# A change to a kernel

A Trainium2 kernel in Tile for eight cores. Each change is traced through the code before it is run; then its result is given, and at the end why.

## The inputs

From the reference program:

~~~python
kernel_name = 'mk_sandwich_d1_jaxref_r4_d23767'
_drawn_inputs = setup_float32
def setup_float32(seed: int=0):
    np.random.seed(seed)
    _w = jnp.asarray
    def _L0_attn_setup():
        import jax, jax.numpy as jnp
        import numpy as np
        def log_g(x):
            return jnp.where(x >= 0, jnp.log(jax.nn.relu(x) + 0.5), -jax.nn.softplus(-x))
        key = jax.random.key(0)
        k1, k2, k3 = jax.random.split(key, 3)
        B, S, D = (4, 1024, 512)
        D_INNER = int(D * 1.5)
        x = jax.random.normal(k1, (B, S, D), dtype=jnp.float32)
        w_hg = jax.random.normal(k2, (D, 2 * D_INNER), dtype=jnp.float32) * D ** (-0.5)
        w_out = jax.random.normal(k3, (D_INNER, D), dtype=jnp.float32) * D_INNER ** (-0.5)
        return {'x': x, 'w_hg': w_hg, 'w_out': w_out}
    _L0_attn_in = _L0_attn_setup()
    def _L0_ffn_setup():
        import jax, jax.numpy as jnp
        import numpy as np
        NUM_EXPERTS = 8
        TOP_K = 2
        EMB = 512
        MLP = 1024
        B, S = (4, 256)
        key = jax.random.key(0)
        ks = jax.random.split(key, 5)
        scale_x = 1.0
        return {'x': jax.random.normal(ks[0], (B, S, EMB), dtype=jnp.float32), 'gate_kernel': jax.random.normal(ks[1], (EMB, NUM_EXPERTS), dtype=jnp.float32) / np.sqrt(EMB), 'w0_kernel': jax.random.normal(ks[2], (NUM_EXPERTS, EMB, MLP), dtype=jnp.float32) / np.sqrt(EMB), 'w1_kernel': jax.random.normal(ks[3], (NUM_EXPERTS, EMB, MLP), dtype=jnp.float32) / np.sqrt(EMB), 'wo_kernel': jax.random.normal(ks[4], (NUM_EXPERTS, MLP, EMB), dtype=jnp.float32) / np.sqrt(MLP)}
    _L0_ffn_in = _L0_ffn_setup()
    _d = {'L0_attn_x': _L0_attn_in['x'], 'L0_attn_w_hg': _L0_attn_in['w_hg'], 'L0_attn_w_out': _L0_attn_in['w_out'], 'L0_ffn_gate_kernel': _L0_ffn_in['gate_kernel'], 'L0_ffn_w0_kernel': _L0_ffn_in['w0_kernel'], 'L0_ffn_w1_kernel': _L0_ffn_in['w1_kernel'], 'L0_ffn_wo_kernel': _L0_ffn_in['wo_kernel']}
    _x0 = _d['L0_attn_x']
    _d['L0_attn_x'] = jax.random.normal(jax.random.fold_in(jax.random.key(0), 1), (2, 1024, 512), dtype=_x0.dtype)
    del _x0
    return _d
def setup_float32(seed=0):
    import zlib
    import numpy as np
    out = dict(_drawn_inputs(seed))
    spreads = {}
    factors = {}
    for name, (base, spread) in spreads.items():
        noise = np.random.default_rng([zlib.crc32(name.encode()), seed]).standard_normal(out[name].shape)
        drawn = base * np.exp(spread * noise) if base else spread * noise
        out[name] = jnp.asarray(drawn.astype(out[name].dtype))
    for name, factor in factors.items():
        out[name] = (out[name] * factor).astype(out[name].dtype)
    return out
def setup_inputs():
    return {k: jnp.asarray(v).astype(jnp.bfloat16) for k, v in setup_float32(0).items()}
~~~

## The kernel

This version passes the check below. Lines that stand in the diff are not repeated here, as marked.

~~~python
# ... lines 1 to 6 stand in the diff
I32 = mybir.dt.int32
# ... lines 8 to 272 stand in the diff
~~~

## The check

Each version is built for the chip and then run in the instruction-level simulator with its race detector on. The run must end, and the outputs must be finite and agree with the reference within bounds. A version can fail by a data race, a semaphore race, a deadlock, NaN or inf, wrong values, a read of memory that it has not written, or a refusal by the build. The simulator fills memory that was never written with NaN and refuses most reads of bytes that still belong to an earlier tile. Tile gives a tile its slot at its first write; tiles of one tag take their slots in the order in which the code first writes them, while other ready work may be reordered; a deadlock over slots is found when the kernel is built.

## Change 1, to the kernel above

~~~diff
--- before.py
+++ after.py
@@ -1,6 +1,7 @@
 import numpy as np
 from concourse import mybir
 import concourse.bass as bass
+from concourse.libnrt import PhysicalAddress, get_dma_mask_from_physical, logical_to_physical_core_id
 BF = mybir.dt.bfloat16
 F16 = mybir.dt.float16
 F32 = mybir.dt.float32
@@ -8,265 +9,424 @@
 U32 = mybir.dt.uint32
 ALU = mybir.AluOpType
 ACT = mybir.ActivationFunctionType
+ET = mybir.EngineType
 RG = [list(range(8))]
 EPS = 1e-5
+DEPTH = 4
+NE = 4
+W = 384
+YW = 1024 + W
 def input_shard_spec():
-    return {"L0_attn_x": ("core_a", ("core_b", "hbm"), None)}
+    return {
+        "L0_attn_x": ("core_a", ("core_b", "hbm"), None),
+        "L0_ffn_w0_kernel": ("hbm", None, None),
+        "L0_ffn_w1_kernel": ("hbm", None, None),
+        "L0_ffn_wo_kernel": ("hbm", None, None),
+    }
 def kernel(tc, ins, outs):
     nc = tc.nc
+    pe = nc.tensor
     x_in = ins["L0_attn_x"]
     whg_in = ins["L0_attn_w_hg"]
     wout_in = ins["L0_attn_w_out"]
     g_in = ins["L0_ffn_gate_kernel"]
     w0_in, w1_in, wo_in = ins["L0_ffn_w0_kernel"], ins["L0_ffn_w1_kernel"], ins["L0_ffn_wo_kernel"]
     out = outs[0]
-    cmask = np.zeros((8, 16), np.float32)
+    ctab = np.zeros((8, 20), np.float32)
     for c in range(8):
         for s in range(8):
             m = 1.0 if (s // 4 == c // 4 and s % 4 < c % 4) else 0.0
-            cmask[c, s] = m
-            cmask[c, 8 + s] = 1.0 - m
-    cmask_t = nc.inline_tensor(cmask, name="cmask")
+            ctab[c, s] = m
+            ctab[c, 8 + s] = 1.0 - m
+        ctab[c, 16:20] = NE * (c % 2) + np.arange(NE)
+    ctab_t = nc.inline_tensor(ctab, name="ctab")
     sb_cm = tc.sbuf_pool(name="sb", bufs=1)
     sb = sb_cm.__enter__()
-    wpool_cm = tc.sbuf_pool(name="wp", bufs=4)
-    wp = wpool_cm.__enter__()
+    at_cm = tc.sbuf_pool(name="at", bufs=1)
+    ps_cm = tc.psum_pool(name="ps", bufs=1)
+    ps = ps_cm.__enter__()
+    at = at_cm.__enter__()
+    chain = []
+    def load(dst, src):
+        d = nc.sync.dma_start(out=dst, in_=src)
+        if len(chain) >= DEPTH:
+            tc.add_manual_dep(d.ins, chain[-DEPTH].ins.name, mybir.DependencyInfo(mybir.DependencyClass.Sync, mybir.DependencyReason.DATA), reason="pace")
+        chain.append(d)
     x_sb = sb.tile([128, 2, 512], BF, name="x_sb")
-    nc.sync.dma_start(out=x_sb[:], in_=x_in[0].rearrange("(t p) d -> p t d", p=128))
-    whg = sb.tile([128, 4, 1536], BF, name="whg")
+    nc.sync.dma_start(out=x_sb[:, 0], in_=x_in[0, 0:128])
+    nc.scalar.dma_start(out=x_sb[:, 1], in_=x_in[0, 128:256])
+    whg = at.tile([128, 4, 1536], BF, name="whg")
     whg_v = whg_in.rearrange("(k p) e -> p k e", p=128)
     for lo in (0, 384):
         nc.sync.dma_start(out=whg[:, :, lo:lo + 384], in_=whg_v[:, :, lo:lo + 384])
         nc.sync.dma_start(out=whg[:, :, 768 + lo:1152 + lo], in_=whg_v[:, :, 768 + lo:1152 + lo])
-    wout = sb.tile([128, 6, 512], BF, name="wout")
+    wout = at.tile([128, 6, 512], BF, name="wout")
     nc.sync.dma_start(out=wout[:], in_=wout_in.rearrange("(k p) d -> p k d", p=128))
     gk = sb.tile([128, 4, 8], BF, name="gk")
     nc.scalar.dma_start(out=gk[:], in_=g_in.rearrange("(k p) e -> p k e", p=128))
     pid = nc.scalar.partition_id()
-    cm = sb.tile([128, 16], F32, name="cm")
-    nc.scalar.dma_start(out=cm[:], in_=cmask_t[bass.ds(pid, 1), :].to_broadcast([128, 16]))
-    wts = []
-    for e in range(8):
-        w0 = wp.tile([128, 4, 1024], BF, name="w0")
-        w1 = wp.tile([128, 4, 1024], BF, name="w1")
-        wo = wp.tile([128, 8, 512], BF, name="wo")
-        nc.sync.dma_start(out=w0[:], in_=w0_in[e].rearrange("(k p) m -> p k m", p=128))
-        nc.sync.dma_start(out=w1[:], in_=w1_in[e].rearrange("(k p) m -> p k m", p=128))
-        nc.sync.dma_start(out=wo[:], in_=wo_in[e].rearrange("(k p) d -> p k d", p=128))
+    cm = sb.tile([128, 20], F32, name="cm")
+    nc.scalar.dma_start(out=cm[:], in_=ctab_t[bass.ds(pid, 1), :].to_broadcast([128, 20]))
+    wts, walls = [], []
+    for e in range(NE):
+        wall = sb.tile([128, 24, 512], BF, name=f"wall_{e}")
+        walls.append(wall)
+        w0 = wall[:, 0:8].rearrange("p (k a) m -> p k (a m)", a=2)
+        w1 = wall[:, 8:16].rearrange("p (k a) m -> p k (a m)", a=2)
+        wo = wall[:, 16:24]
+        for dst, srcw in ((w0, w0_in[e]), (w1, w1_in[e]), (wo, wo_in[e])):
+            n = dst.shape[1]
+            sv = srcw.rearrange("(k p) m -> p k m", p=128)
+            for q in range(4):
+                load(dst[:, q * n // 4:(q + 1) * n // 4], sv[:, q * n // 4:(q + 1) * n // 4])
         wts.append((w0, w1, wo))
-    id32 = sb.tile([128, 128], F32, name="id32")
-    nc.gpsimd.memset(id32[:], 1.0)
-    nc.gpsimd.affine_select(out=id32[:], in_=id32[:], pattern=[[-1, 128]], compare_op=ALU.is_equal, fill=0.0, base=0, channel_multiplier=1)
+    hb = [ps.tile([128, 512], F32, name=f"hb{i}") for i in range(4)]
+    yb = [ps.tile([128, 512], F32, name=f"yb{i}") for i in range(2)]
+    G = ps.tile([128, 512], F32, name="G")
+    H = ps.tile([128, 2, 4, 128], F16, name="H")
+    zb = sb.tile([128, 512], BF, name="zb")
+    nc.vector.memset(zb[:], 0.0)
+    def warm(n, rhs):
+        for _ in range(n):
+            pe.matmul(hb[3][:, 0:rhs.shape[1]], zb[:, 0:128], rhs, start=True, stop=True, skip_group_check=True)
+    pe.matmul(G[:], zb[:, 0:128], zb[:], start=True, stop=True, skip_group_check=True)
+    warm(8, zb[:])
+    tiny = sb.tile([128, 1], F32, name="tiny")
+    nc.vector.memset(tiny[:], 0.0)
+    nc.scalar.activation(tiny[:], tiny[:], ACT.Sigmoid)
+    nhalf = sb.tile([128, 1], F32, name="nhalf")
+    nc.vector.memset(nhalf[:], -0.5)
+    zeros = sb.tile([128, 256], F32, name="zeros")
+    nc.vector.memset(zeros[:], 0.0)
+    onesf = sb.tile([128, 9], F32, name="onesf")
+    nc.vector.memset(onesf[:], 1.0)
+    ones16 = sb.tile([128, 128], F16, name="ones16")
+    nc.gpsimd.memset(ones16[:], 1.0)
     id16 = sb.tile([128, 128], F16, name="id16")
-    nc.gpsimd.tensor_copy(id16[:], id32[:])
-    idb = sb.tile([128, 128], BF, name="idb")
-    nc.gpsimd.tensor_copy(idb[:], id32[:])
+    nc.gpsimd.affine_select(out=id16[:], in_=ones16[:], pattern=[[-1, 128]], compare_op=ALU.is_equal, fill=0.0, base=0, channel_multiplier=1)
     ones = sb.tile([128, 128], BF, name="ones")
     nc.gpsimd.memset(ones[:], 1.0)
     tri = sb.tile([128, 128], BF, name="tri")
     nc.gpsimd.affine_select(out=tri[:], in_=ones[:], pattern=[[1, 128]], compare_op=ALU.is_gt, fill=0.0, base=0, channel_multiplier=-1)
-    iota1 = sb.tile([128, 256], BF, name="iota1")
-    nc.gpsimd.iota(iota1[:], pattern=[[1, 256]], base=1, channel_multiplier=0, allow_small_or_imprecise_dtypes=True)
-    iota8 = sb.tile([128, 8], F32, name="iota8")
-    nc.gpsimd.iota(iota8[:], pattern=[[1, 8]], base=0, channel_multiplier=0, allow_small_or_imprecise_dtypes=True)
-    zeros = sb.tile([128, 256], F32, name="zeros")
-    nc.vector.memset(zeros[:], 0.0)
-    nhalf = sb.tile([128, 1], F32, name="nhalf")
-    nc.vector.memset(nhalf[:], -0.5)
-    def stats(src, nm):
+    idb = sb.tile([128, 128], BF, name="idb")
+    nc.gpsimd.affine_select(out=idb[:], in_=ones[:], pattern=[[-1, 128]], compare_op=ALU.is_equal, fill=0.0, base=0, channel_multiplier=1)
+    def rstd(mv, nm):
+        rs = sb.tile([128, 1], F32, name=f"rs_{nm}")
+        ve = sb.tile([128, 1], F32, name=f"ve_{nm}")
+        nc.vector.tensor_scalar(out=ve[:], in0=mv[:, 1:2], scalar1=EPS, scalar2=None, op0=ALU.add)
+        nc.gpsimd.tensor_tensor(out=rs[:], in0=ve[:], in1=nhalf[:], op=ALU.pow)
+        return rs
+    def stats(srcap, nm):
         st = sb.tile([128, 6], F32, name=f"st_{nm}")
         mv = sb.tile([128, 2], F32, name=f"mv_{nm}")
-        rs = sb.tile([128, 1], F32, name=f"rs_{nm}")
-        ve = sb.tile([128, 1], F32, name=f"ve_{nm}")
-        nc.vector.bn_stats(st[:], src)
+        nc.vector.bn_stats(st[:], srcap)
         nc.vector.bn_aggr(mv[:], st[:])
-        nc.vector.tensor_scalar(out=ve[:], in0=mv[:, 1:2], scalar1=EPS, scalar2=None, op0=ALU.add)
-        nc.gpsimd.tensor_tensor(out=rs[:], in0=ve[:], in1=nhalf[:], op=ALU.pow)
-        return mv, rs
+        return mv, rstd(mv, nm)
     x1s = sb.tile([128, 2, 512], F32, name="x1s")
     x2n = sb.tile([128, 2, 512], F16, name="x2n")
+    xpe = sb.tile([128, 2, 512], F16, name="xpe")
+    ypo = sb.tile([128, 2, 512], BF, name="ypo")
+    ype = sb.tile([128, 2, 512], BF, name="ype")
+    xo = sb.tile([128, 2, 512], BF, name="xo")
+    every = walls[0][:, 0:16].rearrange("p (r t) d -> p r t d", t=2)
+    recv = sb.tile([96, 128], F16, name="recv")
     shift = sb.tile([128, 2], F32, name="shift")
-    posm = sb.tile([128, 2, 8], F32, name="posm")
-    wmat = sb.tile([128, 2, 8], F32, name="wmat")
-    cnt_i = sb.tile([1, 8], I32, name="cnt_i")
-    with tc.sbuf_pool(name="at", bufs=1) as at, tc.psum_pool(name="aps", bufs=2) as ap:
-        xnT = at.tile([128, 4, 256], F16, name="xnT")
-        for t in range(2):
-            mv, rs = stats(x_sb[:, t], f"x{t}")
-            xn = at.tile([128, 512], F16, name="xn", bufs=2)
-            nc.vector.tensor_scalar(out=xn[:], in0=x_sb[:, t], scalar1=mv[:, 0:1], scalar2=rs[:], op0=ALU.subtract, op1=ALU.mult)
-            tr = ap.tile([128, 4, 128], F16, name="tr")
-            for k in range(4):
-                nc.tensor.transpose(tr[:, k], xn[:, k * 128:(k + 1) * 128], id16[:])
-            nc.scalar.copy(xnT[:, :, t * 128:(t + 1) * 128], tr[:])
-        hl = at.tile([128, 6, 256], F16, name="hl")
-        Ac = at.tile([128, 6, 256], F16, name="Ac")
+    posm = sb.tile([128, 4, NE], F32, name="posm")
+    posb = sb.tile([128, 4, NE], F32, name="posb")
+    w12 = sb.tile([128, 4, 2], F32, name="w12")
+    slot = sb.tile([128, 4, 2], F32, name="slot")
+    cnt_i = sb.tile([1, 16], I32, name="cnt_i")
+    off_i = sb.tile([1, 8], I32, name="off_i")
+    yp = sb.tile([128, 4, YW], BF, name="yp")
+    mkz = sb.tile([128, 8, NE], BF, name="mkz")
+    nc.vector.memset(mkz[:], 0.0)
+    sA = sb.tile([128, 6, 9], F32, name="sA")
+    sH = sb.tile([128, 6, 9], F32, name="sH")
+    nc.vector.memset(sA[:], 0.0)
+    nc.vector.memset(sH[:], 0.0)
+    cc8 = sb.tile([128, 9], F32, name="cc8")
+    nc.vector.memset(cc8[:, 0:1], 0.0)
+    def to_pair(cc, dst, srcap, sem):
+        for arm in tc.SwitchCoreId([ET.Pool], n=128):
+            pa = PhysicalAddress.from_phys(arm.pa.phys ^ 1)
+            cc.remote_dma(dst, srcap, remote_sem=sem, pid=pa.pnc, routing_id=pa.rid, dma_engine_mask=0xFFFF)
+        cc.wait_inc(sem, 16, acquire=[dst])
+    cc_cm = tc.collective(replica_groups=RG, shared_outs=[recv[:], xpe[:]], sems=2)
+    cc = cc_cm.__enter__()
+    xnT = at.tile([128, 4, 256], F16, name="xnT")
+    for t in range(2):
+        mv, rs = stats(x_sb[:, t], f"x{t}")
+        xn = sb.tile([128, 512], F16, name=f"xn{t}")
+        nc.vector.tensor_scalar(out=xn[:], in0=x_sb[:, t], scalar1=mv[:, 0:1], scalar2=rs[:], op0=ALU.subtract, op1=ALU.mult)
+        for k in range(4):
+            pe.transpose(H[:, t, k], xn[:, k * 128:(k + 1) * 128], id16[:])
+        nc.scalar.copy(xnT[:, :, t * 128:(t + 1) * 128], H[:, t])
+    hl = at.tile([128, 6, 256], F16, name="hl")
+    Ac = at.tile([128, 6, 256], F16, name="Ac")
+    with tc.sbuf_pool(name="sc", bufs=3) as sc:
         for j in range(6):
-            ps = ap.tile([128, 2, 256], F32, name="hg")
+            hg = hb[j % 3][:].rearrange("p (s c) -> p s c", s=2)
             for s in range(2):
                 for k in range(4):
-                    nc.tensor.matmul(ps[:, s], whg[:, k, s * 768 + j * 128:s * 768 + (j + 1) * 128], xnT[:, k], start=(k == 0), stop=(k == 3))
-            sg = at.tile([128, 2, 256], F32, name="sg", bufs=2)
-            nc.scalar.activation(sg[:], ps[:], ACT.Sigmoid)
-            a = at.tile([128, 256], F32, name="a", bufs=2)
-            nc.scalar.activation(a[:], ps[:, 1], ACT.Sigmoid, scale=-1.0)
-            g = at.tile([128, 256], F32, name="g", bufs=2)
-            nc.vector.scalar_tensor_tensor(out=g[:], in0=ps[:, 0], scalar=0.5, in1=sg[:, 0], op0=ALU.add, op1=ALU.max)
-            v = at.tile([128, 256], F32, name="v", bufs=2)
+                    pe.matmul(hg[:, s], whg[:, k, s * 768 + j * 128:s * 768 + (j + 1) * 128], xnT[:, k], start=(k == 0), stop=(k == 3), skip_group_check=True)
+            sg = sc.tile([128, 2, 256], F32, name="sg")
+            nc.scalar.activation(sg[:], hg, ACT.Sigmoid)
+            a = sc.tile([128, 256], F32, name="a")
+            nc.scalar.activation(a[:], hg[:, 1], ACT.Sigmoid, scale=-1.0)
+            g = sc.tile([128, 256], F32, name="g")
+            nc.vector.scalar_tensor_tensor(out=g[:], in0=hg[:, 0], scalar=0.5, in1=sg[:, 0], op0=ALU.add, op1=ALU.max)
+            v = sc.tile([128, 256], F32, name="v")
             nc.gpsimd.tensor_tensor(out=v[:], in0=g[:], in1=sg[:, 1], op=ALU.mult)
             nc.vector.tensor_tensor_scan(out=Ac[:, j], data0=a[:], data1=zeros[:], initial=1.0, op0=ALU.mult, op1=ALU.add)
             nc.vector.tensor_tensor_scan(out=hl[:, j], data0=a[:], data1=v[:], initial=0.0, op0=ALU.mult, op1=ALU.add)
-        ends = at.tile([128, 12], F32, name="ends")
-        nc.vector.tensor_copy(ends[:, 0:6], Ac[:, :, 255])
-        nc.vector.tensor_copy(ends[:, 6:12], hl[:, :, 255])
-        pe_t = ap.tile([12, 128], F32, name="sm")
-        nc.tensor.transpose(pe_t[:], ends[:], id32[:])
-        endsT = at.tile([12, 128], F32, name="endsT")
-        nc.vector.tensor_copy(endsT[:], pe_t[:])
-        recv = at.tile([96, 128], F32, name="recv")
-        with tc.collective(replica_groups=RG, shared_outs=[recv[:]], sems=1) as cc:
-            inc = cc.remote_dma_broadcast_einops(recv[:], endsT[:], remote_sem=cc.sems[0], repeat="R p f -> S (R p) f")
-            cc.wait_inc(cc.sems[0], inc, acquire=[recv[:]])
-        ops = [ap.tile([128, 512], F32, name="o") for _ in range(2)]
-        for t in range(2):
-            for j in range(6):
-                nc.tensor.matmul(ops[t][:], hl[:, j, t * 128:(t + 1) * 128], wout[:, j], start=(j == 0), stop=False)
-        rps = ap.tile([128, 8, 12], F32, name="sm")
-        nc.tensor.transpose(rps[:].rearrange("p a b -> p (a b)"), recv[:], id32[0:96, 0:96])
-        sA = at.tile([128, 6, 9], F32, name="sA")
-        sH = at.tile([128, 6, 9], F32, name="sH")
-        nc.vector.memset(sA[:], 0.0)
-        nc.vector.memset(sH[:], 0.0)
-        rv = rps[:].rearrange("p r i -> p i r")
-        cm_m = cm[:, 0:8].unsqueeze(1).to_broadcast([128, 6, 8])
-        cm_n = cm[:, 8:16].unsqueeze(1).to_broadcast([128, 6, 8])
-        nc.vector.tensor_tensor(out=sA[:, :, 1:9], in0=rv[:, 0:6], in1=cm_n, op=ALU.max)
-        nc.vector.tensor_tensor(out=sH[:, :, 1:9], in0=rv[:, 6:12], in1=cm_m, op=ALU.mult)
-        hin = at.tile([128, 6, 9], F32, name="hin")
-        nc.vector.tensor_tensor_scan(out=hin[:].rearrange("p a b -> p (a b)"), data0=sA[:].rearrange("p a b -> p (a b)"), data1=sH[:].rearrange("p a b -> p (a b)"), initial=0.0, op0=ALU.mult, op1=ALU.add)
-        Ah = at.tile([128, 6, 256], F16, name="Ah")
+    ends = sb.tile([128, 12], F16, name="ends")
+    nc.vector.tensor_copy(ends[:, 0:6], Ac[:, :, 255])
+    nc.vector.tensor_copy(ends[:, 6:12], hl[:, :, 255])
+    pe.transpose(H[0:12, 0, 0], ends[:], id16[:])
+    endsT = sb.tile([12, 128], F16, name="endsT")
+    ecp = nc.vector.tensor_copy(endsT[:], H[0:12, 0, 0])
+    inc = cc.remote_dma_broadcast_einops(recv[:], endsT[:], remote_sem=cc.sems[0], repeat="R p f -> S (R p) f")
+    cc.wait_inc(cc.sems[0], inc, acquire=[recv[:]])
+    def later(ins_):
+        tc.add_manual_dep(ins_.ins, ecp.ins.name, mybir.DependencyInfo(mybir.DependencyClass.Sync, mybir.DependencyReason.DATA), reason="idle time")
+    iota1 = sb.tile([128, 512], F16, name="iota1")
+    later(nc.gpsimd.iota(iota1[:], pattern=[[1, 512]], base=1, channel_multiplier=0, allow_small_or_imprecise_dtypes=True))
+    iota10 = sb.tile([128, 1024], F16, name="iota10")
+    later(nc.gpsimd.iota(iota10[:], pattern=[[1, 1024]], base=1, channel_multiplier=0, allow_small_or_imprecise_dtypes=True))
+    later(nc.vector.memset(yp[:], 0.0))
+    for t in range(2):
         for j in range(6):
+            pe.matmul(yb[t][:], hl[:, j, t * 128:(t + 1) * 128], wout[:, j], start=(j == 0), stop=False, skip_group_check=True)
+    rps = H[:, 1, 0, 0:96].rearrange("p (a b) -> p a b", a=8)
+    pe.transpose(H[:, 1, 0, 0:96], recv[:], id16[0:96, 0:96])
+    rv = rps.rearrange("p r i -> p i r")
+    cm_m = cm[:, 0:8].unsqueeze(1).to_broadcast([128, 6, 8])
+    cm_n = cm[:, 8:16].unsqueeze(1).to_broadcast([128, 6, 8])
+    nc.vector.tensor_tensor(out=sA[:, :, 1:9], in0=rv[:, 0:6], in1=cm_n, op=ALU.max)
+    nc.vector.tensor_tensor(out=sH[:, :, 1:9], in0=rv[:, 6:12], in1=cm_m, op=ALU.mult)
+    hin = sb.tile([128, 6, 9], F32, name="hin")
+    nc.vector.tensor_tensor_scan(out=hin[:].rearrange("p a b -> p (a b)"), data0=sA[:].rearrange("p a b -> p (a b)"), data1=sH[:].rearrange("p a b -> p (a b)"), initial=0.0, op0=ALU.mult, op1=ALU.add)
+    Ah = at.tile([128, 6, 256], F16, name="Ah")
+    for j in range(6):
+        if True:
             nc.vector.tensor_scalar(out=Ah[:, j], in0=Ac[:, j], scalar1=hin[:, j, 8:9], scalar2=None, op0=ALU.mult)
-        for t in range(2):
-            for j in range(6):
-                nc.tensor.matmul(ops[t][:], Ah[:, j, t * 128:(t + 1) * 128], wout[:, j], start=False, stop=(j == 5))
-        masks = []
-        for t in range(2):
-            mv, rs = stats(ops[t][:], f"o{t}")
-            nc.vector.scalar_tensor_tensor(out=x1s[:, t], in0=ops[t][:], scalar=rs[:], in1=x_sb[:, t], op0=ALU.mult, op1=ALU.add)
-            nc.gpsimd.tensor_tensor(out=shift[:, t:t + 1], in0=mv[:, 0:1], in1=rs[:], op=ALU.mult)
-            mv2, rs2 = stats(x1s[:, t], f"y{t}")
-            nc.vector.tensor_scalar(out=x2n[:, t], in0=x1s[:, t], scalar1=mv2[:, 0:1], scalar2=rs2[:], op0=ALU.subtract, op1=ALU.mult)
-            tr = ap.tile([128, 4, 128], F16, name="tr")
-            for k in range(4):
-                nc.tensor.transpose(tr[:, k], x2n[:, t, k * 128:(k + 1) * 128], id16[:])
-            x2T = at.tile([128, 4, 128], F16, name="x2T", bufs=2)
-            nc.scalar.copy(x2T[:], tr[:])
-            lp = ap.tile([128, 8], F32, name="sm")
-            for k in range(4):
-                nc.tensor.matmul(lp[:], x2T[:, k], gk[:, k], start=(k == 0), stop=(k == 3))
-            lg = at.tile([128, 8], F32, name="lg", bufs=2)
-            nc.vector.tensor_copy(lg[:], lp[:])
-            mx = at.tile([128, 8], F32, name="mx", bufs=2)
-            nc.vector.max(mx[:], lg[:])
-            ix = at.tile([128, 8], U32, name="ix", bufs=2)
-            nc.vector.max_index(ix[:], mx[:], lg[:])
-            ixf = at.tile([128, 2], F32, name="ixf", bufs=2)
-            nc.vector.tensor_copy(ixf[:], ix[:, 0:2])
-            dd = at.tile([128, 1], F32, name="dd", bufs=2)
-            nc.vector.tensor_tensor(out=dd[:], in0=mx[:, 0:1], in1=mx[:, 1:2], op=ALU.subtract)
-            w12 = at.tile([128, 2], F32, name="w12", bufs=2)
-            nc.scalar.activation(w12[:, 0:1], dd[:], ACT.Sigmoid)
-            nc.scalar.activation(w12[:, 1:2], dd[:], ACT.Sigmoid, scale=-1.0)
-            m1 = at.tile([128, 8], F32, name="m1", bufs=2)
-            nc.vector.tensor_scalar(out=m1[:], in0=iota8[:], scalar1=ixf[:, 0:1], scalar2=None, op0=ALU.is_equal)
-            mk = at.tile([128, 8], BF, name="mk", bufs=2)
-            nc.vector.scalar_tensor_tensor(out=mk[:], in0=iota8[:], scalar=ixf[:, 1:2], in1=m1[:], op0=ALU.is_equal, op1=ALU.add)
-            masks.append(mk)
-            rp = ap.tile([128, 8], F32, name="sm")
-            if t == 1:
-                nc.tensor.matmul(rp[:], ones[:], masks[0][:], start=True, stop=False)
-            nc.tensor.matmul(rp[:], tri[:], mk[:], start=(t == 0), stop=True)
-            nc.vector.scalar_tensor_tensor(out=posm[:, t], in0=rp[:], scalar=1.0, in1=mk[:], op0=ALU.add, op1=ALU.mult)
-            wa = at.tile([128, 8], F32, name="wa", bufs=2)
-            nc.vector.tensor_scalar(out=wa[:], in0=iota8[:], scalar1=ixf[:, 1:2], scalar2=w12[:, 1:2], op0=ALU.is_equal, op1=ALU.mult)
-            nc.vector.scalar_tensor_tensor(out=wmat[:, t], in0=m1[:], scalar=w12[:, 0:1], in1=wa[:], op0=ALU.mult, op1=ALU.add)
-        cp = ap.tile([128, 8], F32, name="sm")
-        for t in range(2):
-            nc.tensor.matmul(cp[:], ones[:], masks[t][:], start=(t == 0), stop=(t == 1))
-        nc.vector.tensor_scalar(out=cnt_i[:], in0=cp[0:1, :], scalar1=1.0, scalar2=None, op0=ALU.max)
-    with tc.sbuf_pool(name="ff", bufs=2) as ff, tc.psum_pool(name="fps", bufs=1) as fp:
-        pe = nc.tensor
-        srs = []
-        for e in range(8):
-            c = pe.value_load(cnt_i[0:1, e:e + 1], min_val=1, max_val=256)
-            sr = pe.shape_register(e)
-            pe.move_shape([sr], [[(1, c), (1, 1), (1, 1), (1, 1)]])
-            srs.append(sr)
-        hb = [fp.tile([128, 2, 256], F32, name=f"hb{i}") for i in range(3)]
-        yb = [fp.tile([128, 2, 256], F32, name=f"yb{i}") for i in range(2)]
-        trb = fp.tile([128, 2, 512], BF, name="trb")
-        acc = [fp.tile([128, 512], F32, name=f"acc{i}") for i in range(2)]
-        for z in hb + yb:
-            nc.vector.memset(z[:], 0.0)
-        for e in range(8):
-            sr = srs[e]
-            w0, w1, wo = wts[e]
-            P = [ff.tile([128, 256], BF, name=f"P{t}") for t in range(2)]
-            Pw = [ff.tile([128, 256], BF, name=f"Pw{t}") for t in range(2)]
-            for t in range(2):
-                nc.vector.tensor_scalar(out=P[t][:], in0=iota1[:], scalar1=posm[:, t, e:e + 1], scalar2=None, op0=ALU.is_equal)
-                nc.gpsimd.tensor_scalar(out=Pw[t][:], in0=iota1[:], scalar1=posm[:, t, e:e + 1], scalar2=wmat[:, t, e:e + 1], op0=ALU.is_equal, op1=ALU.mult)
-            xg = ff.tile([128, 4, 256], BF, name="xg")
-            for d in range(4):
-                for t in range(2):
-                    pe.matmul(yb[d // 2][:, d % 2].shape_from_register(sr), x2n[:, t, d * 128:(d + 1) * 128], P[t][:].shape_from_register(sr), start=(t == 0), stop=(t == 1), skip_group_check=True)
-            nc.scalar.copy(xg[:, 0:2], yb[0][:])
-            nc.vector.tensor_copy(xg[:, 2:4], yb[1][:])
-            C = ff.tile([128, 2, 256], BF, name="C")
-            for sl in range(2):
-                for t in range(2):
-                    pe.transpose(trb[:, 0, sl * 256 + t * 128:sl * 256 + (t + 1) * 128], Pw[t][:, sl * 128:(sl + 1) * 128], idb[:])
-            nc.vector.tensor_copy(C[:], trb[:, 0].rearrange("p (a b) -> p a b", a=2))
-            hT = ff.tile([128, 8, 256], BF, name="hT")
-            for m in range(8):
-                h = hb[(e * 8 + m) % 3]
-                for s, w in ((0, w0), (1, w1)):
-                    for k in range(4):
-                        pe.matmul(h[:, s].shape_from_register(sr), w[:, k, m * 128:(m + 1) * 128], xg[:, k].shape_from_register(sr), start=(k == 0), stop=(k == 3), skip_group_check=True)
-                sl_ = ff.tile([128, 256], BF, name="sl", bufs=3)
-                nc.scalar.activation(sl_[:], h[:, 0], ACT.Silu)
-                nc.vector.tensor_tensor(out=hT[:, m], in0=sl_[:], in1=h[:, 1], op=ALU.mult)
-            yT = ff.tile([128, 4, 256], BF, name="yT")
-            for d in range(4):
-                for k in range(8):
-                    pe.matmul(yb[d // 2][:, d % 2].shape_from_register(sr), wo[:, k, d * 128:(d + 1) * 128], hT[:, k].shape_from_register(sr), start=(k == 0), stop=(k == 7), skip_group_check=True)
-            nc.scalar.copy(yT[:, 0:2], yb[0][:])
-            nc.vector.tensor_copy(yT[:, 2:4], yb[1][:])
-            ysl = ff.tile([128, 2, 512], BF, name="ysl")
-            for sl in range(2):
-                for d in range(4):
-                    pe.transpose(trb[:, sl, d * 128:(d + 1) * 128], yT[:, d, sl * 128:(sl + 1) * 128], idb[:])
-            nc.scalar.copy(ysl[:, 0], trb[:, 0])
-            nc.vector.tensor_copy(ysl[:, 1], trb[:, 1])
-            for t in range(2):
-                for sl in range(2):
-                    pe.matmul(acc[t][:], C[:, sl, t * 128:(t + 1) * 128], ysl[:, sl], start=(e == 0 and sl == 0), stop=(e == 7 and sl == 1))
-        xo = sb.tile([128, 2, 512], BF, name="xo")
-        for t in range(2):
-            mv, rs = stats(acc[t][:], f"f{t}")
-            nb = sb.tile([128, 1], F32, name=f"nb{t}")
-            nc.vector.scalar_tensor_tensor(out=nb[:], in0=mv[:, 0:1], scalar=rs[:], in1=shift[:, t:t + 1], op0=ALU.mult, op1=ALU.add)
-            x2 = ff.tile([128, 512], F32, name="x2")
-            nc.vector.scalar_tensor_tensor(out=x2[:], in0=acc[t][:], scalar=rs[:], in1=x1s[:, t], op0=ALU.mult, op1=ALU.add)
-            nc.vector.tensor_scalar(out=xo[:, t], in0=x2[:], scalar1=nb[:], scalar2=None, op0=ALU.subtract)
-        every = ff.tile([128, 8, 2, 512], BF, name="every", bufs=1)
-        with tc.collective(replica_groups=RG, shared_outs=[every[:]], sems=1) as cc:
-            inc = cc.remote_dma_broadcast_einops(every[:].rearrange("p a b c -> p a (b c)"), xo[:].rearrange("p b c -> p (b c)"), remote_sem=cc.sems[0], repeat="R p f -> S p R f")
-            cc.wait_inc(cc.sems[0], inc, acquire=[every[:]])
-        ov = out.rearrange("b (q t p) d -> p (b q) t d", t=2, p=128)
-        for r in range(8):
-            eng = nc.sync if r % 2 == 0 else nc.scalar
-            eng.dma_start(out=ov[:, r], in_=every[:, r])
-    wpool_cm.__exit__(None, None, None)
+    for t in range(2):
+        for j in range(6):
+            pe.matmul(yb[t][:], Ah[:, j, t * 128:(t + 1) * 128], wout[:, j], start=False, stop=(j == 5), skip_group_check=True)
+    warm(14, Ah[:, 5])
+    x2T = at.tile([128, 4, 4, 128], F16, name="x2T")
+    lp = G[:, 0:32].rearrange("p (t e) -> p t e", t=4)
+    def logits(t, srcap, eng):
+        for k in range(4):
+            pe.transpose(H[:, t % 2, k], srcap[:, k * 128:(k + 1) * 128], id16[:])
+        eng(x2T[:, t], H[:, t % 2])
+        for k in range(4):
+            pe.matmul(lp[:, t], x2T[:, t, k], gk[:, k], start=(k == 0), stop=(k == 3), skip_group_check=True)
+    for t in range(2):
+        mv, rs = stats(yb[t][:], f"o{t}")
+        nc.vector.scalar_tensor_tensor(out=x1s[:, t], in0=yb[t][:], scalar=rs[:], in1=x_sb[:, t], op0=ALU.mult, op1=ALU.add)
+        nc.gpsimd.tensor_tensor(out=shift[:, t:t + 1], in0=mv[:, 0:1], in1=rs[:], op=ALU.mult)
+        mv2, rs2 = stats(x1s[:, t], f"y{t}")
+        nc.vector.tensor_scalar(out=x2n[:, t], in0=x1s[:, t], scalar1=mv2[:, 0:1], scalar2=rs2[:], op0=ALU.subtract, op1=ALU.mult)
+    to_pair(cc, xpe[:], x2n[:], cc.sems[1])
+    for t in range(2):
+        logits(t, x2n[:, t], nc.scalar.copy)
+    warm(8, x2n[:, 1, 0:256])
+    logits(2, xpe[:, 0], nc.scalar.copy)
+    logits(3, xpe[:, 1], nc.vector.tensor_copy)
+    mx = sb.tile([128, 4, 8], F32, name="mx")
+    ix = sb.tile([128, 4, 8], U32, name="ix")
+    lg = sb.tile([128, 4, 8], F32, name="lg")
+    nc.vector.tensor_copy(lg[:, 0:2], lp[:, 0:2])
+    nc.vector.tensor_copy(lg[:, 2:4], lp[:, 2:4])
+    for t in range(4):
+        nc.vector.max(mx[:, t], lg[:, t])
+        nc.vector.max_index(ix[:, t], mx[:, t], lg[:, t])
+    ixf = sb.tile([128, 4, 2], F32, name="ixf")
+    nc.vector.tensor_copy(ixf[:], ix[:, :, 0:2])
+    own = cm[:, 16:20].unsqueeze(1).to_broadcast([128, 4, NE])
+    mj = [sb.tile([128, 4, NE], BF, name=f"mj{j}") for j in range(2)]
+    for j in range(2):
+        nc.vector.tensor_tensor(out=mj[j][:], in0=own, in1=ixf[:, :, j:j + 1].to_broadcast([128, 4, NE]), op=ALU.is_equal)
+    mk = mkz[:, 4:8]
+    nc.vector.tensor_tensor(out=mk, in0=mj[0][:], in1=mj[1][:], op=ALU.add)
+    rp = G[:, 32:52].rearrange("p (t e) -> p t e", t=5)
+    for s_ in range(1, 5):
+        pe.matmul(rp, ones[:], mkz[:, 4 - s_:9 - s_], start=(s_ == 1), stop=False, skip_group_check=True)
+    pe.matmul(rp[:, 0:4], tri[:], mk, start=False, stop=True, skip_group_check=True)
+    warm(8, xpe[:, 1, 0:256])
+    nc.vector.scalar_tensor_tensor(out=posm[:], in0=rp[:, 0:4], scalar=1.0, in1=mk, op0=ALU.add, op1=ALU.mult)
+    nc.vector.tensor_scalar(out=cc8[:, 1:5], in0=rp[:, 4], scalar1=float(W), scalar2=None, op0=ALU.min)
+    nc.vector.tensor_scalar(out=cnt_i[:, 0:4], in0=cc8[0:1, 1:5], scalar1=1.0, scalar2=None, op0=ALU.max)
+    rsb = sb.tile([128, 5, NE], F32, name="rsb")
+    nc.vector.tensor_copy(rsb[:], rp)
+    xt = [x2n[:, 0], x2n[:, 1], xpe[:, 0], xpe[:, 1]]
+    cc_cm.__exit__(None, None, None)
+    at_cm.__exit__(None, None, None)
+    ff_cm = tc.sbuf_pool(name="ff", bufs=2)
+    ff = ff_cm.__enter__()
+    srs = {}
+    def shape(b, val):
+        sr = pe.shape_register(b)
+        pe.move_shape([sr], [[(1, val), (1, 1), (1, 1), (1, 1)]])
+        srs[b] = sr
+    cregs = [pe.alloc_register(f"cnt{e}") for e in range(4)]
+    pe.load(cregs, cnt_i[0:1, 0:4])
+    for e in range(4):
+        shape(e, pe.snap(cregs[e], min_val=1, max_val=W))
+    gb = [yb[0], yb[1], G]
+    lb = hb + [G]
+    lbn = [0]
+    def onehots(b):
+        e, pm, w = (b, posm, W) if b < 4 else (b - 4, posb, 128)
+        P = [ff.tile([128, W], BF, name=f"P{t}") for t in range(4)]
+        eng = nc.gpsimd if b == 3 else nc.vector
+        for t in range(4):
+            eng.tensor_scalar(out=P[t][:, 0:w], in0=iota1[:, 0:w], scalar1=pm[:, t, e:e + 1], scalar2=None, op0=ALU.is_equal)
+        return P
+    def gather(b, P):
+        w = W if b < 4 else 128
+        xg = ff.tile([128, 4, W], BF, name="xg", bufs=4)
+        for d in range(4):
+            z = gb[d % 3 if b == 0 else d % 2]
+            for t in range(4):
+                pe.matmul(z[:, 0:w].shape_from_register(srs[b]), xt[t][:, d * 128:(d + 1) * 128], P[t][:, 0:w].shape_from_register(srs[b]), start=(t == 0), stop=(t == 3), skip_group_check=True)
+            (nc.scalar.copy if d % 2 == 0 else nc.vector.tensor_copy)(xg[:, d, 0:w], z[:, 0:w])
+        return xg
+    def L1(b, xg):
+        w0, w1, _ = wts[b % 4]
+        w = W if b < 4 else 128
+        hT = ff.tile([128, 8, W], BF, name="hT")
+        for m in range(8):
+            h = [lb[lbn[0] % 5], lb[(lbn[0] + 1) % 5]]
+            lbn[0] += 2
+            for s, wt in ((0, w0), (1, w1)):
+                for k in range(4):
+                    pe.matmul(h[s][:, 0:w].shape_from_register(srs[b]), wt[:, k, m * 128:(m + 1) * 128], xg[:, k, 0:w].shape_from_register(srs[b]), start=(k == 0), stop=(k == 3), skip_group_check=True)
+            sl_ = ff.tile([128, W], BF, name="sl", bufs=3)
+            nc.scalar.activation(sl_[:, 0:w], h[0][:, 0:w], ACT.Silu)
+            nc.vector.tensor_tensor(out=hT[:, m, 0:w], in0=sl_[:, 0:w], in1=h[1][:, 0:w], op=ALU.mult)
+        return hT
+    def L2(b, hT, off):
+        wo = wts[b % 4][2]
+        w = W if b < 4 else 128
+        for d in range(4):
+            z = yb[d % 2]
+            for k in range(8):
+                pe.matmul(z[:, 0:w].shape_from_register(srs[b]), wo[:, k, d * 128:(d + 1) * 128], hT[:, k, 0:w].shape_from_register(srs[b]), start=(k == 0), stop=(k == 7), skip_group_check=True)
+            (nc.scalar.copy if d % 2 == 0 else nc.vector.tensor_copy)(yp[:, d, bass.ds(off[d % 2], w)], z[:, 0:w])
+    xgs = [gather(0, onehots(0))]
+    nc.vector.tensor_scalar(out=cc8[:, 5:9], in0=rsb[:, 4], scalar1=float(-W), scalar2=0.0, op0=ALU.add, op1=ALU.max)
+    incl = sb.tile([128, 9], F32, name="incl")
+    nc.vector.tensor_tensor_scan(out=incl[:], data0=onesf[:], data1=cc8[:], initial=0.0, op0=ALU.mult, op1=ALU.add)
+    nc.vector.tensor_copy(off_i[:], incl[0:1, 0:8])
+    nc.vector.tensor_copy(cnt_i[:, 4:8], cc8[0:1, 5:9])
+    ov_f = sb.tile([1, 1], F32, name="ov_f")
+    nc.vector.reduce_max(ov_f[:], cc8[0:1, 5:9], axis=mybir.AxisListType.X)
+    nc.vector.tensor_copy(cnt_i[:, 8:9], ov_f[:])
+    any_over = nc.values_load(cnt_i[0:1, 8:9], engines=(ET.PE, ET.Activation, ET.DVE), min_val=0, max_val=128, skip_runtime_bounds_check_because="at most 512 tokens")
+    cut = sb.tile([1, 4], F32, name="cut")
+    nc.gpsimd.iota(cut[:], pattern=[[128, 4]], base=512, channel_multiplier=0, allow_small_or_imprecise_dtypes=True)
+    fl = sb.tile([1, 4], F32, name="fl")
+    nc.vector.tensor_tensor(out=fl[:], in0=incl[0:1, 8:9].to_broadcast([1, 4]), in1=cut[:], op=ALU.is_gt)
+    nc.vector.tensor_scalar(out=cnt_i[:, 9:13], in0=fl[:], scalar1=511.0, scalar2=1.0, op0=ALU.mult, op1=ALU.add)
+    nc.vector.tensor_scalar(out=posb[:], in0=posm[:], scalar1=float(-W), scalar2=None, op0=ALU.add)
+    dd = sb.tile([128, 4], F32, name="dd")
+    nc.vector.tensor_tensor(out=dd[:], in0=mx[:, :, 0], in1=mx[:, :, 1], op=ALU.subtract)
+    nc.scalar.activation(w12[:, :, 0], dd[:], ACT.Sigmoid)
+    nc.scalar.activation(w12[:, :, 1], dd[:], ACT.Sigmoid, scale=-1.0)
+    hts = [L1(0, xgs[0])]
+    dlt = sb.tile([128, 4], F32, name="dlt")
+    nc.vector.scalar_tensor_tensor(out=dlt[:], in0=incl[:, 4:8], scalar=float(-W), in1=incl[:, 0:4], op0=ALU.add, op1=ALU.subtract)
+    gs = sb.tile([128, 4, NE], F32, name="gs")
+    hi = sb.tile([128, 4, NE], F32, name="hi")
+    nc.vector.scalar_tensor_tensor(out=gs[:], in0=rsb[:, 0:4], scalar=1.0, in1=incl[:, 0:4].unsqueeze(1).to_broadcast([128, 4, NE]), op0=ALU.add, op1=ALU.add)
+    nc.vector.scalar_tensor_tensor(out=hi[:], in0=rsb[:, 0:4], scalar=W - 0.5, in1=dlt[:].unsqueeze(1).to_broadcast([128, 4, NE]), op0=ALU.is_gt, op1=ALU.mult)
+    nc.vector.tensor_tensor(out=gs[:], in0=gs[:], in1=hi[:], op=ALU.add)
+    gm = sb.tile([128, 4, 2, NE], F32, name="gm")
+    for j in range(2):
+        nc.vector.tensor_tensor(out=gm[:, :, j], in0=gs[:], in1=mj[j][:], op=ALU.mult)
+    nc.vector.reduce_sum(slot[:].unsqueeze(3), gm[:], axis=mybir.AxisListType.X)
+    offs = []
+    for nm, eng in (("a", nc.scalar), ("v", nc.vector)):
+        rg = [eng.alloc_register(f"off{nm}{e}") for e in range(8)]
+        eng.load(rg, off_i[0:1, 0:8])
+        offs.append([eng.snap(r, min_val=0, max_val=1024) for r in rg])
+    for e in range(1, 4):
+        xgs.append(gather(e, onehots(e)))
+    C = ff.tile([128, 8, 512], F16, name="C", bufs=1)
+    for t in range(4):
+        pa = ff.tile([128, 1024], F16, name="pa")
+        pb = ff.tile([128, 1024], F16, name="pb")
+        for j, q in enumerate((pa, pb)):
+            nc.vector.tensor_scalar(out=q[:], in0=iota10[:], scalar1=slot[:, t, j:j + 1], scalar2=w12[:, t, j:j + 1], op0=ALU.is_equal, op1=ALU.mult)
+        nc.gpsimd.tensor_tensor(out=pa[:], in0=pa[:], in1=pb[:], op=ALU.add)
+        for hf in range(2):
+            for sl in range(4):
+                pe.transpose(H[:, hf, sl], pa[:, (hf * 4 + sl) * 128:(hf * 4 + sl + 1) * 128], id16[:])
+            nc.scalar.copy(C[:, hf * 4:hf * 4 + 4, t * 128:(t + 1) * 128], H[:, hf])
+    for e in range(1, 4):
+        hts.append(L1(e, xgs[e]))
+        L2(e - 1, hts[e - 1], (offs[0][e - 1], offs[1][e - 1]))
+    L2(3, hts[3], (offs[0][3], offs[1][3]))
+    with tc.If(any_over > 0, preferred_fallthrough_block=False):
+        for e in range(4):
+            ce = nc.values_load(cnt_i[0:1, 4 + e:5 + e], engines=(ET.PE, ET.Activation, ET.DVE), min_val=0, max_val=128, skip_runtime_bounds_check_because="at most 512 tokens")
+            with tc.If(ce > 0):
+                shape(4 + e, ce)
+                xg = gather(4 + e, onehots(4 + e))
+                L2(4 + e, L1(4 + e, xg), (offs[0][4 + e], offs[1][4 + e]))
+    cregs2 = [pe.alloc_register(f"wid{e}") for e in range(4)]
+    pe.load(cregs2, cnt_i[0:1, 9:13])
+    for i in range(4):
+        shape(8 + i, pe.snap(cregs2[i], min_val=1, max_val=512))
+    c2_cm = tc.collective(replica_groups=RG, shared_outs=[ype[:], walls[0][:]], sems=4)
+    c2 = c2_cm.__enter__()
+    ysl = walls[1][:, 0:8]
+    for sl in range(8):
+        z = gb[sl % 3]
+        for d in range(4):
+            pe.matmul(z[:, d * 128:(d + 1) * 128], yp[:, d, sl * 128:(sl + 1) * 128], idb[:], start=True, stop=True, skip_group_check=True)
+        (nc.scalar.copy if sl % 2 == 0 else nc.vector.tensor_copy)(ysl[:, sl], z[:])
+    acc = [z[:] for z in hb]
+    def combine(t):
+        for sl in range(8):
+            o, r = acc[t], ysl[:, sl]
+            if sl >= 4:
+                o, r = o.shape_from_register(srs[4 + sl]), r.shape_from_register(srs[4 + sl])
+            pe.matmul(o, C[:, sl, t * 128:(t + 1) * 128], r, start=(sl == 0), stop=False, skip_group_check=True)
+    for t in (2, 3):
+        combine(t)
+        (nc.scalar.copy if t == 2 else nc.vector.tensor_copy)(ypo[:, t - 2], acc[t])
+    for t in (0, 1):
+        combine(t)
+    for t in range(2):
+        to_pair(c2, ype[:, t], ypo[:, t], c2.sems[t])
+    ov = out.rearrange("b (q t p) d -> p (b q) t d", t=2, p=128)
+    for t in range(2):
+        pe.matmul(acc[t], idb[:], ype[:, t], start=False, stop=True, skip_group_check=True)
+        mv, rs = stats(acc[t], f"f{t}")
+        nb = sb.tile([128, 1], F32, name=f"nb{t}")
+        nc.vector.scalar_tensor_tensor(out=nb[:], in0=mv[:, 0:1], scalar=rs[:], in1=shift[:, t:t + 1], op0=ALU.mult, op1=ALU.add)
+        x2 = ff.tile([128, 512], F32, name="x2")
+        nc.vector.scalar_tensor_tensor(out=x2[:], in0=acc[t], scalar=rs[:], in1=x1s[:, t], op0=ALU.mult, op1=ALU.add)
+        nc.vector.tensor_scalar(out=xo[:, t], in0=x2[:], scalar1=nb[:], scalar2=None, op0=ALU.subtract)
+    for t in range(2):
+        for arm in tc.SwitchCoreId([ET.Pool], n=512):
+            lgc = arm.logical
+            r = lgc % 8
+            par = arm.pa.node_id & 1
+            p0 = logical_to_physical_core_id(lgc - r, par, trn_type="TRN2")
+            if r:
+                pa_ = PhysicalAddress.from_phys(p0, node_id=arm.pa.node_id)
+                c2.remote_dma(every[:, r, t], xo[:, t], remote_sem=c2.sems[2 + t], pid=pa_.pnc, routing_id=pa_.rid, dma_engine_mask=get_dma_mask_from_physical(arm.pa.phys, p0))
+            else:
+                tot = sum(bin(get_dma_mask_from_physical(logical_to_physical_core_id(lgc + q, par, trn_type="TRN2"), p0)).count("1") for q in range(1, 8))
+                c2.wait_inc(c2.sems[2 + t], tot, acquire=[every[:, 1:8, t]])
+        nc.sync.dma_start(out=ov[:, 0, t], in_=xo[:, t])
+        nc.sync.dma_start(out=ov[:, 1:4, t], in_=every[:, 1:4, t])
+        nc.scalar.dma_start(out=ov[:, 4:8, t], in_=every[:, 4:8, t])
+    c2_cm.__exit__(None, None, None)
+    ff_cm.__exit__(None, None, None)
+    ps_cm.__exit__(None, None, None)
     sb_cm.__exit__(None, None, None)
~~~

### Trace

**Step 1, the hunks.**
- Header: physical-core helpers; `NE=4`, `W=384`, `YW=1408`, `DEPTH=4`. Expert weights shard over `hbm`; `ctab` gains columns 16:20.
- Pools `sb`, `ps`, `at`; paced `load`; weights in `walls[0..3]`; PSUM `hb` x4, `yb` x2, `G`, `H`.
- Attention: `hg` in `hb[0..2]`, F16 `ends`/`recv`, collective `cc` with two semaphores, pair exchange into `xpe`.
- Router over four token tiles: `lp`, `rp` in `G`; `mkz`, `posm`, `cc8`, `cnt_i`.
- Experts: `onehots`, `gather`, `L1`, `L2` into `yp`; overflow under `tc.If`; `slot`, `C`, `combine`.
- Tail: collective `c2`, `ype`, gather to one core into `every` (inside `walls[0]`), output DMAs.

**Step 2, space.** `H` is 2*4*128*2 = 2048 bytes, so PSUM holds 4+2+1+1 = 8 banks exactly. In SBUF the walls are 4*24576 = 98304 bytes per partition; `ff` is near 53 KiB, `at` near 34 KiB and closed before `ff` opens, and the rest of `sb` near 40 KiB. The total is well below 208 KiB.

**Step 3, weights.** `w0` is a contiguous regrouping of `wall[:, 0:8]` to [128,4,1024]; n=4 gives pieces of one k, and `wo` n=8 gives pieces of two. Load 0 to 3 have no edge, load 4 waits for load 0, load 47 for load 43. All edges point backwards, so no cycle arises. Core c gets experts 4*(c%2) to +3 if the hbm coordinate is c%2, which is what `NE * (c % 2)` assumes.

**Step 4, scan exchange.** `recv` has 8*12 = 96 rows, filled by the broadcast and acquired on `cc.sems[0]` before the transpose. Does Pool block itself? Each core sends before its wait, and the delayed iotas need only `ecp`, which precedes the send. No cycle. The `yb[t]` groups stay open across the exchange; `warm` writes only `hb[3]` and transposes only `H`, so no other start clears those bits.

**Step 5, shared banks.** `lp` groups in `G` run one after another; each start clears bits, not data, and closed groups keep their values. The first `rp` matmul depends on `lg`, hence on all `lp` groups. Its start covers all 20 columns, the next three add, then `tri` adds to 16. Nothing else writes `G` in between. Could DVE read `lp[:, 0:2]` while PE writes `lp[:, 2:4]`? Same tile, same bank: Tile orders any same-bank pair of two engines, and the same answers both halves of `H`.

**Step 6, ranks.** For s_=1 the slice is `mkz[:, 3:8]`, for s_=4 `mkz[:, 0:5]`; output i receives mask tile i-s_. Summed, i=0 gets nothing, i=2 gets tiles 0 and 1, i=4 gets all four. The zero half comes from the memset. So `rp[:, 4]` is the count and `posm` is rank+1.

**Step 7, offsets.** `cc8` is 0, four min(count,384), four max(count-384,0). The scan gives `incl[e]` as the main offset, `incl[4+e]` as the overflow offset, `incl[8]` as the total, at most 1024. A write of 384 columns from 1024 ends at 1408 = YW. `slot` is incl[e]+rank+1, plus incl[4+e]-384-incl[e] for rank at or above 384, which is the overflow position plus one. `iota10` starts at 1 and reaches 1024, exact in F16. A token not routed here has slot 0 and matches nothing.

**Step 8, stale columns.** Matmuls write c columns while copies read 384. Is the rest finite? `hb[0..2]` are filled by `hg`, `hb[3]` by `warm`, `G` by the zero matmul, and `yb` by the projection, all 512 columns. Later matmuls read only c columns of `xg` and `hT`. A tail in `yp` is overwritten by the next block; each d row has one engine, d even on Activation and d odd on VectorE, in order. The last tail meets zero rows of `C`. An empty expert runs one column of zeros. The 1024 columns read start from `memset(yp[:], 0.0)`.

**Step 9, slots.** `xg` has four buffers for four gathers before the L1 loop. `P` has two per tag: e=2 waits for gather 0, earlier in order. `hT` has two: L1(2) takes the slot of `hts[0]`, whose last reader L2(0) stands before it; L1(3) follows L2(1). No slot cycle. In the If, b=4..7 use `nc.vector` in `onehots`, so only PE, Activation and VectorE, the engines holding `any_over` and `ce`, execute there. Shape indices 8 to 11 are new against 0 to 7; the Trainium skill does not give a limit for them.

**Step 10, combine.** sl=0 starts 512 columns of `acc[t]`; sl 1 to 3 add. For sl=4 the register is 512 if total > 512, otherwise 1, and then that `C` block is zero; sl=7 uses cut 896. The groups for t=2,3 never set stop, but last_mm does nothing on trn2 as the Trainium skill's PSUM page states, and the group check is skipped. Tiles 2 and 3 are the peer's tiles 0 and 1, so `ypo` goes back to the right place, and `idb` adds `ype` onto set bits. `ysl` lies in `walls[1]`, whose expert reads, overflow included, precede it in a tracked tile.

**Step 11, pair transfers.** Mask 0xFFFF has 16 bits and the wait is 16. `xpe` and `ype[:, t]` have separate semaphores, so no increment of one meets the other's wait. Readiness covers `shared_outs`, which name `xpe`, `ype` and `walls[0]`; the second collective enters after the If that last reads `walls[0]`.

**Step 12, final gather.** Core r sends to the first core of its group, which waits on `c2.sems[2 + t]` for the sum of seven masks; t=0 and t=1 are separate. Could the root's Pool wait starve a peer? Both pair transfers were sent before it. Slot 0 comes from `xo`, slots 1 to 7 from the acquired bytes, and `ov` maps r to 256 tokens.
On the other seven cores the same DMAs read `walls[0]` with no arrival: weight bytes, written and finite, but not the result. Whether their outputs are compared cannot be read from the printed lines; `if r:` with a named root indicates that core 0 holds the result.

**Step 13, operands.** Each VectorE op has at most one PSUM tensor; GpSimd ops (`pow`, `P`, `pa` add) are in SBUF. `tr`-style transposes keep F16 on both sides with even unit-step runs. Pairings of F16 with BF appear in both operand orders, neither of them fp32.

**Step 14, weighing.** No certain fault was found. The riskiest access is the output read of `every[:, 1:8, t]`: on the root it is closed by `c2.wait_inc(c2.sems[2 + t], tot, acquire=[every[:, 1:8, t]])`; on the others only wrong values could follow, if those were compared. Behind that come the shape-register indices. The forecast is a pass.

Verdict before the run: it passes the check (chance of passing: 76 in 100).

### Result

The version passed the check.

## Why change 1 passed

A near version read memory that it had not written, or went out of bounds:

~~~text
concourse.bass_interp.WorkerFailure: Worker process crashed during simulation: 5 (exit code 1), 6 (exit code 1), 7 (exit code 1), 8 (exit code 1)
Worker 5 raised RuntimeError: Attempt to read data for psum tensor G_177 (id: 7) accessed memory that's partially uninitialized
(The other workers' errors are in this exception's `raised`, and on stderr.)
~~~

From that version to this one:

~~~diff
--- before.py
+++ after.py
@@ -90,5 +90,6 @@
         for _ in range(n):
             pe.matmul(hb[3][:, 0:rhs.shape[1]], zb[:, 0:128], rhs, start=True, stop=True, skip_group_check=True)
-    warm(9, zb[:])
+    pe.matmul(G[:], zb[:, 0:128], zb[:], start=True, stop=True, skip_group_check=True)
+    warm(8, zb[:])
     tiny = sb.tile([128, 1], F32, name="tiny")
     nc.vector.memset(tiny[:], 0.0)
@@ -258,4 +259,6 @@
     nc.vector.tensor_scalar(out=cc8[:, 1:5], in0=rp[:, 4], scalar1=float(W), scalar2=None, op0=ALU.min)
     nc.vector.tensor_scalar(out=cnt_i[:, 0:4], in0=cc8[0:1, 1:5], scalar1=1.0, scalar2=None, op0=ALU.max)
+    rsb = sb.tile([128, 5, NE], F32, name="rsb")
+    nc.vector.tensor_copy(rsb[:], rp)
     xt = [x2n[:, 0], x2n[:, 1], xpe[:, 0], xpe[:, 1]]
     cc_cm.__exit__(None, None, None)
@@ -314,5 +317,5 @@
             (nc.scalar.copy if d % 2 == 0 else nc.vector.tensor_copy)(yp[:, d, bass.ds(off[d % 2], w)], z[:, 0:w])
     xgs = [gather(0, onehots(0))]
-    nc.vector.tensor_scalar(out=cc8[:, 5:9], in0=rp[:, 4], scalar1=float(-W), scalar2=0.0, op0=ALU.add, op1=ALU.max)
+    nc.vector.tensor_scalar(out=cc8[:, 5:9], in0=rsb[:, 4], scalar1=float(-W), scalar2=0.0, op0=ALU.add, op1=ALU.max)
     incl = sb.tile([128, 9], F32, name="incl")
     nc.vector.tensor_tensor_scan(out=incl[:], data0=onesf[:], data1=cc8[:], initial=0.0, op0=ALU.mult, op1=ALU.add)
@@ -338,6 +341,6 @@
     gs = sb.tile([128, 4, NE], F32, name="gs")
     hi = sb.tile([128, 4, NE], F32, name="hi")
-    nc.vector.scalar_tensor_tensor(out=gs[:], in0=rp[:, 0:4], scalar=1.0, in1=incl[:, 0:4].unsqueeze(1).to_broadcast([128, 4, NE]), op0=ALU.add, op1=ALU.add)
-    nc.vector.scalar_tensor_tensor(out=hi[:], in0=rp[:, 0:4], scalar=W - 0.5, in1=dlt[:].unsqueeze(1).to_broadcast([128, 4, NE]), op0=ALU.is_gt, op1=ALU.mult)
+    nc.vector.scalar_tensor_tensor(out=gs[:], in0=rsb[:, 0:4], scalar=1.0, in1=incl[:, 0:4].unsqueeze(1).to_broadcast([128, 4, NE]), op0=ALU.add, op1=ALU.add)
+    nc.vector.scalar_tensor_tensor(out=hi[:], in0=rsb[:, 0:4], scalar=W - 0.5, in1=dlt[:].unsqueeze(1).to_broadcast([128, 4, NE]), op0=ALU.is_gt, op1=ALU.mult)
     nc.vector.tensor_tensor(out=gs[:], in0=gs[:], in1=hi[:], op=ALU.add)
     gm = sb.tile([128, 4, 2, NE], F32, name="gm")
~~~

The easiest place to break was bank `G`. The router writes only columns 0:32 (`lp`) and 32:52 (`rp`). Then `gather(0, ...)` takes `gb[d % 3 if b == 0 else d % 2]`, so d=2 lands in `G`. Its matmuls fill only the register's c columns, while the copy reads `z[:, 0:w]` with w=384. If c is below 384, columns from max(c, 52) to 383 need an earlier write. `pe.matmul(G[:], zb[:, 0:128], zb[:], start=True, stop=True, skip_group_check=True)` supplies it by writing zeros to all 512. `L1` also rotates through `G`, and its activation and multiply read `[:, 0:w]` in the same way.

The near version had `warm(9, zb[:])`, which writes only `hb[3]`, and stopped with `G_177` "partially uninitialized". The message names the tensor, not the reader; the d=2 copy of `gather(0)` is likely. The deciding rule, that a copy out of PSUM needs every element it reads written, comes from the message and the check.

The same diff adds `rsb`. In the near version `gs`, `hi` and `cc8[:, 5:9]` read `rp` after `gather(0)` had reused `G`. Where c exceeds 48, `cc8[:, 5:9]` would read gathered values in columns 48:52; where it exceeds 32, `gs` and `hi`, which follow `L1(0)`, would read what `L1(0)` left in columns 32:48. Here `nc.vector.tensor_copy(rsb[:], rp)` saves them first. That fault's separate effect was not run.

On a chip. No chip run of this version is shown, and a pass in the simulator leaves that open.

The trace in hindsight. The forecast was right. Step 8 decided it: it asked about stale columns and closed `G` "by the zero matmul", the line the near version lacks. Step 12 is false in "the root's Pool wait": `c2.wait_inc` has no `block_collective=True`, so it executes nothing on Pool and holds later accesses to `every[:, 1:8, t]`. The trace left the second risk untouched: steps 6 and 7 use ranks and offsets without saying that `rsb` preserves them from `gather(0)`. The result settles two open doubts for the check: shape indices 8 to 11 build, and the other seven cores' leftover `walls[0]` bytes did not fail it. No step rested on left-out lines.

To carry over. When a PSUM tile used for narrow results is also given to matmuls of register-set width, check that every column of the fixed-width copy was written before, and that the narrow results were copied out before the reuse.
